# A change to a kernel

A Trainium2 kernel in Tile for eight cores. Each change is traced through the code before it is run; then its result is given, and at the end why.

## The inputs

From the reference program:

~~~python
kernel_name = 'mk_conv_attn_hybrid_d2_conv_nchw256_r2_53d833'
~~~

The reference program's inputs, by name, type and shape, before any split over the cores:

~~~text
x: bfloat16 [4, 128, 32, 32]
L0_conv_theta_w: bfloat16 [64, 128]
L0_conv_phi_w: bfloat16 [64, 128]
L0_conv_proj_w: bfloat16 [128, 128]
L1_attn_Wk: bfloat16 [128, 128]
L1_attn_bk: bfloat16 [128]
L1_attn_Wq: bfloat16 [128, 128]
L1_attn_bq: bfloat16 [128]
L1_attn_Wv: bfloat16 [128, 128]
L1_attn_bv: bfloat16 [128]
L1_ffn_Wg: bfloat16 [128, 8]
L1_ffn_bg: bfloat16 [8]
L1_ffn_W1: bfloat16 [8, 128, 512]
L1_ffn_b1: bfloat16 [8, 512]
L1_ffn_W2: bfloat16 [8, 512, 128]
L1_ffn_b2: bfloat16 [8, 128]
~~~

## The kernel

This version passes the check below.

~~~python
import contextlib
import numpy as np
from concourse import bass, mybir
from concourse.libnrt import get_dma_mask_from_physical, logical_to_physical_core_id
from concourse.replica_groups import get_hbm_peer
from concourse.masks import make_identity
F32 = mybir.dt.float32
BF = mybir.dt.bfloat16
U32 = mybir.dt.uint32
ACTF = mybir.ActivationFunctionType
OP = mybir.AluOpType
ET = mybir.EngineType
GROUPS = [list(range(8))]
RLO, RHI = 1e-25, 1e20
def input_shard_spec():
    return {"x": (("core_a", "core_b"), None, None, None)}
def kernel(tc, ins, outs):
    nc = tc.nc
    out = outs[0]
    x = ins["x"]
    E, H = 8, 512
    sc = float(1.0 / np.sqrt(128.0))
    with (
        tc.sbuf_pool(name="const", bufs=1) as cp,
        tc.sbuf_pool(name="work", bufs=4) as wp,
        tc.psum_pool(name="big", bufs=2) as pbig,
        tc.psum_pool(name="acc", bufs=2) as pacc,
        tc.psum_pool(name="misc", bufs=2) as pm,
    ):
        stack = contextlib.ExitStack()
        thw = cp.tile([64, 128], BF, name="thw")
        phw = cp.tile([64, 128], BF, name="phw")
        pjw = cp.tile([128, 128], BF, name="pjw")
        xf = cp.tile([128, 1024], BF, name="xf")
        xq = cp.tile([128, 514], BF, name="xq")
        xall = cp.tile([128, 8, 514], BF, name="xall")
        nhalf = cp.tile([128, 4], F32, name="nhalf")
        ones1 = cp.tile([128, 128], BF, name="ones1")
        bad = cp.tile([1, 1], mybir.dt.int32, name="bad")
        wqk = cp.tile([128, 2, 128], BF, name="wqk")
        wv = cp.tile([128, 128], BF, name="wv")
        bq = cp.tile([128, 1], BF, name="bq")
        bvb = cp.tile([128, 128], BF, name="bvb")
        w1 = cp.tile([128, E, H], BF, name="w1")
        w1b = cp.tile([128, E, H], BF, name="w1b")
        w1p = cp.tile([128, E, H], BF, name="w1p")
        w2 = cp.tile([128, E, 4, 128], BF, name="w2")
        wg = cp.tile([128, E], BF, name="wg")
        wgb = cp.tile([128, E], BF, name="wgb")
        wgp = cp.tile([128, E], BF, name="wgp")
        b2 = cp.tile([128, 128], BF, name="b2")
        ident = cp.tile([128, 128], BF, name="ident")
        warm = cp.tile([128, 512], BF, name="warm")
        eps = cp.tile([128, 1], F32, name="eps")
        iota8 = cp.tile([128, 8], F32, name="iota8")
        V0 = cp.tile([128, 8, 130], BF, name="V0")
        mine = cp.tile([128, 4, 258], BF, name="mine")
        theirs = cp.tile([128, 4, 258], BF, name="theirs")
        CH = [(0, 3), (3, 4)]
        everys = [cp.tile([128, 8, (b - a) * 128], BF, name=f"every{n}") for n, (a, b) in enumerate(CH)]
        nc.gpsimd.memset(b2[:], 0.0)
        nc.sync.dma_start(out=xf[:], in_=x.rearrange("b c h w -> (b c) (h w)"))
        nc.scalar.dma_start(out=phw[:], in_=ins["L0_conv_phi_w"][:, :])
        nc.sync.dma_start(out=thw[:], in_=ins["L0_conv_theta_w"][:, :])
        nc.scalar.dma_start(out=wqk[:, 0, :], in_=ins["L1_attn_Wq"][:, :])
        nc.scalar.preload_act_table_set("natural_log_exp_and_others")
        nc.sync.dma_start(out=pjw[:], in_=ins["L0_conv_proj_w"][:, :])
        nc.sync.dma_start(out=wqk[:, 1, :], in_=ins["L1_attn_Wk"][:, :])
        nc.sync.dma_start(out=bq[:], in_=ins["L1_attn_bq"].rearrange("(p o) -> p o", o=1))
        nc.sync.dma_start(out=wv[:], in_=ins["L1_attn_Wv"][:, :])
        nc.sync.dma_start(out=bvb[:], in_=ins["L1_attn_bv"].rearrange("(o d) -> o d", o=1).to_broadcast([128, 128]))
        w1d = ins["L1_ffn_W1"]
        nc.sync.dma_start(out=w1[:], in_=w1d.rearrange("e d h -> d e h"))
        nc.sync.dma_start(out=w1b[:], in_=w1d[:, 127:128, :].rearrange("e o h -> o e h").to_broadcast([128, E, H]))
        nc.sync.dma_start(out=w1p[127:128, :, :], in_=ins["L1_ffn_b1"].rearrange("(o e) h -> o e h", o=1))
        nc.sync.dma_start(out=wgp[127:128, :], in_=ins["L1_ffn_bg"].rearrange("(o e) -> o e", o=1))
        nc.sync.dma_start(out=wg[:], in_=ins["L1_ffn_Wg"][:, :])
        nc.sync.dma_start(out=wgb[:], in_=ins["L1_ffn_Wg"][127:128, :].to_broadcast([128, E]))
        nc.sync.dma_start(out=w2[:], in_=ins["L1_ffn_W2"].rearrange("e (p k) d -> p e k d", k=4))
        nc.sync.dma_start(out=b2[0:8, :], in_=ins["L1_ffn_b2"][:, :])
        xl2 = cp.tile([128, 4, 128], BF, name="xl2")
        nc.vector.memset(warm[:], 0.0)
        make_identity(nc, ident[:])
        nc.vector.memset(eps[:], 1e-5)
        nc.vector.memset(ones1[:], 1.0)
        nc.vector.memset(nhalf[:], -0.5)
        nc.vector.memset(V0[:, :, 128:130], 1.0)
        nc.vector.memset(mine[:, :, 256:258], 1.0)
        nc.gpsimd.iota(iota8[:], pattern=[[1, 8]], base=0, channel_multiplier=0, allow_small_or_imprecise_dtypes=True)
        nc.gpsimd.memset(xl2[:, :, 127:128], 1.0)
        def mm(o, l, r, start=True, stop=True):
            nc.tensor.matmul(o, l, r, start=start, stop=stop, skip_group_check=True)
        def acopy(o, i):
            nc.scalar.activation(out=o, in_=i, func=ACTF.Copy)
        vcopy = nc.vector.tensor_copy
        def mtile():
            return pm.tile([128, 512], F32, name="m")
        def big():
            return pbig.tile([128, 1024], F32, name="big")
        def pad(n):
            ps = big()
            for _ in range(n):
                mm(ps[:, 0:512], warm[:, 0:128], warm[:])
        def r3(ap, a):
            return ap.rearrange("p (a b) -> p a b", a=a)
        def fallback():
            kx = cp.tile([128, 8, 128], BF, name="f_k")
            kv1 = cp.tile([128, 8, 130], BF, name="f_v")
            fv0 = cp.tile([128, 8, 130], BF, name="f_v0")
            fb_ = cp.tile([128, 8, 128], F32, name="f_t1b")
            xb = cp.tile([128, 1024], BF, name="f_xb")
            pr = cp.tile([128, 1024], BF, name="f_p")
            pt = cp.tile([128, 8, 128], BF, name="f_pt")
            gq = cp.tile([128, 128], BF, name="f_g")
            xs = cp.tile([128, 128], BF, name="f_xs")
            xsT = cp.tile([128, 128], BF, name="f_xsT")
            ft = cp.tile([128, 128], F32, name="f_t")
            fx = cp.tile([128, 128], BF, name="f_x")
            fxT = cp.tile([128, 128], BF, name="f_xT")
            mx = cp.tile([128, 1], F32, name="f_mx")
            fl = cp.tile([128, 1], F32, name="f_l")
            fst = cp.tile([128, 6], F32, name="f_st")
            fmv = cp.tile([128, 2], F32, name="f_mv")
            frs = cp.tile([128, 1], F32, name="f_rs")
            fm8 = cp.tile([128, 8], F32, name="f_m8")
            fix = cp.tile([128, 8], U32, name="f_ix")
            fif = cp.tile([128, 8], F32, name="f_if")
            fp = cp.tile([128, 2], F32, name="f_pp")
            fw = cp.tile([128, 2, 8], F32, name="f_w")
            fwb = cp.tile([128, 8], BF, name="f_wb")
            fwT = cp.tile([8, 128], BF, name="f_wT")
            fh = cp.tile([128, 4, 128], BF, name="f_h")
            fo = cp.tile([128, 1024], BF, name="f_o")
            nc.vector.memset(fv0[:, :, 128:130], 1.0)
            nc.vector.memset(kv1[:, :, 128:130], 1.0)
            def attend(q, keys, vals, scale):
                ps = big()
                for h in range(2):
                    mm(ps[:, h * 512 : h * 512 + 512], q, keys[h])
                nc.vector.tensor_reduce(out=mx[:], in_=ps[:], axis=mybir.AxisListType.X, op=OP.max)
                nc.vector.tensor_scalar(out=mx[:], in0=mx[:], scalar1=-scale, scalar2=None, op0=OP.mult)
                nc.scalar.activation(out=pr[:], in_=ps[:], func=ACTF.Exp, scale=scale, bias=mx[:])
                for h in range(2):
                    pq = mtile()
                    for t in range(4):
                        o = (h * 4 + t) * 128
                        mm(pq[:, t * 128 : t * 128 + 128], pr[:, o : o + 128], ident[:])
                    vcopy(pt[:, h * 4 : h * 4 + 4, :], r3(pq[:], 4))
                po = pacc.tile([128, 512], F32, name="acc")
                for t in range(8):
                    mm(po[:, 0:129], pt[:, t, :], vals[:, t, 0:129], start=(t == 0), stop=(t == 7))
                nc.vector.reciprocal(out=fl[:], in_=po[:, 128:129])
                return po
            def norm(w):
                nc.vector.bn_stats(out=fst[:], in_=ft[:])
                nc.vector.bn_aggr(out=fmv[:], in_=fst[:])
                nc.scalar.activation(out=frs[:], in_=fmv[:, 1:2], func=ACTF.Ln, bias=eps[:])
                nc.scalar.activation(out=frs[:], in_=frs[:], func=ACTF.Exp, scale=-0.5)
                nc.vector.tensor_scalar(
                    out=fx[:, 0:w], in0=ft[:, 0:w], scalar1=fmv[:, 0:1], scalar2=frs[:], op0=OP.subtract, op1=OP.mult
                )
                if w == 127:
                    nc.vector.memset(fx[:, 127:128], 1.0)
                ps = mtile()
                mm(ps[:, 0:128], fx[:], ident[:])
                return ps
            with tc.For_i(0, 4, 1) as b:
                for hh in range(2):
                    vcopy(xb[:, hh * 512 : hh * 512 + 512], xall[:, bass.ds(b * 2 + hh, 1), 0:512])
                for h in range(2):
                    ps = mtile()
                    for t in range(4):
                        o = (h * 4 + t) * 128
                        mm(ps[:, t * 128 : t * 128 + 128], xb[:, o : o + 128], pjT[:])
                    vcopy(fv0[:, h * 4 : h * 4 + 4, 0:128], r3(ps[:], 4))
                with tc.For_i(0, 8, 1) as i:
                    vcopy(xs[:], xb[:, bass.ds(i * 128, 128)])
                    ps = mtile()
                    mm(ps[:, 0:128], Mt[:], xs[:])
                    vcopy(gq[:], ps[:, 0:128])
                    po = attend(gq[:], [xb[:, 0:512], xb[:, 512:1024]], fv0, 0.125)
                    ps = mtile()
                    mm(ps[:, 0:128], xs[:], ident[:])
                    vcopy(ft[:], ps[:, 0:128])
                    nc.vector.scalar_tensor_tensor(
                        out=ft[:], in0=po[:, 0:128], scalar=fl[:], in1=ft[:], op0=OP.mult, op1=OP.add
                    )
                    nc.vector.tensor_tensor(out=fb_[:, bass.ds(i, 1), :], in0=ft[:], in1=bvb[:], op=OP.add)
                    ps = norm(128)
                    vcopy(fxT[:], ps[:, 0:128])
                    vcopy(kx[:, bass.ds(i, 1), :], fxT[:])
                    ps = mtile()
                    mm(ps[:, 0:128], fxT[:], wv[:])
                    vcopy(kv1[:, bass.ds(i, 1), 0:128], ps[:, 0:128])
                with tc.For_i(0, 8, 1) as i:
                    vcopy(xs[:], kx[:, bass.ds(i, 1), :])
                    ps = mtile()
                    mm(ps[:, 0:128], AT[:], xs[:])
                    nc.vector.tensor_scalar(out=gq[:], in0=ps[:, 0:128], scalar1=gb[:], scalar2=None, op0=OP.add)
                    po = attend(gq[:], [kx[:, 0:4, :], kx[:, 4:8, :]], kv1, sc)
                    vcopy(ft[:], fb_[:, bass.ds(i, 1), :])
                    nc.vector.scalar_tensor_tensor(
                        out=ft[:], in0=po[:, 0:128], scalar=fl[:], in1=ft[:], op0=OP.mult, op1=OP.add
                    )
                    ps = norm(127)
                    vcopy(fxT[:], ps[:, 0:128])
                    lg = mtile()
                    mm(lg[:, 0:8], fxT[:], wgp[:])
                    nc.vector.max(out=fm8[:], in_=lg[:, 0:8])
                    nc.vector.max_index(out=fix[:], in_max=fm8[:], in_values=lg[:, 0:8])
                    vcopy(fif[:], fix[:])
                    nc.vector.tensor_tensor(out=fp[:, 0:1], in0=fm8[:, 0:1], in1=fm8[:, 1:2], op=OP.subtract)
                    nc.scalar.activation(out=fp[:, 0:1], in_=fp[:, 0:1], func=ACTF.Tanh, scale=0.5)
                    nc.vector.tensor_scalar(
                        out=fp[:, 1:2], in0=fp[:, 0:1], scalar1=-0.5, scalar2=0.5, op0=OP.mult, op1=OP.add
                    )
                    nc.vector.tensor_scalar(
                        out=fp[:, 0:1], in0=fp[:, 0:1], scalar1=0.5, scalar2=0.5, op0=OP.mult, op1=OP.add
                    )
                    for n in range(2):
                        nc.vector.tensor_scalar(
                            out=fw[:, n, :], in0=iota8[:], scalar1=fif[:, n : n + 1], scalar2=fp[:, n : n + 1],
                            op0=OP.is_equal, op1=OP.mult,
                        )
                    nc.vector.tensor_tensor(out=fw[:, 0, :], in0=fw[:, 0, :], in1=fw[:, 1, :], op=OP.add)
                    vcopy(fwb[:], fw[:, 0, :])
                    ps = mtile()
                    mm(ps[0:8, 0:128], fwb[:], ident[:])
                    vcopy(fwT[:], ps[0:8, 0:128])
                    for e in range(E):
                        ps = mtile()
                        for k in range(4):
                            mm(ps[:, k * 128 : k * 128 + 128], w1p[:, e, k:512:4], fxT[:])
                        nc.scalar.activation(out=fh[:], in_=r3(ps[:], 4), func=ACTF.Gelu)
                        py = pacc.tile([128, 512], F32, name="acc")
                        for k in range(4):
                            mm(py[:, 0:128], fh[:, k, :], w2[:, e, k, :], start=(k == 0), stop=(k == 3))
                        nc.vector.scalar_tensor_tensor(
                            out=ft[:], in0=py[:, 0:128], scalar=fw[:, 0, e : e + 1], in1=ft[:], op0=OP.mult, op1=OP.add
                        )
                    vcopy(fx[:], ft[:])
                    ps = mtile()
                    mm(ps[:, 0:128], b2[0:8, :], fwT[:], start=True, stop=False)
                    mm(ps[:, 0:128], fx[:], ident[:], start=False, stop=True)
                    vcopy(fo[:, bass.ds(i * 128, 128)], ps[:, 0:128])
                ob_ = out.rearrange("b c h w -> c b (h w)")
                for d0, s0, n in ((0, 0, 512), (640, 512, 384), (512, 896, 128)):
                    nc.sync.dma_start(out=ob_[:, bass.ds(b, 1), d0 : d0 + n], in_=fo[:, s0 : s0 + n])
        Mt = cp.tile([128, 128], BF, name="Mt")
        G0 = cp.tile([128, 512], BF, name="G0")
        pjT = cp.tile([128, 128], BF, name="pjT")
        xT = cp.tile([128, 4, 128], F32, name="xT")
        P0 = [cp.tile([128, 8, 128], BF, name=f"P0_{i}") for i in range(4)]
        rl = cp.tile([128, 8], F32, name="rl")
        mv1 = cp.tile([128, 4, 2], F32, name="mv1")
        mv2 = cp.tile([128, 4, 2], F32, name="mv2")
        rs1 = cp.tile([128, 4], F32, name="rs1")
        rs2 = cp.tile([128, 4], F32, name="rs2")
        lv2 = cp.tile([128, 4], F32, name="lv2")
        t1 = cp.tile([128, 4, 128], F32, name="t1")
        t1b = cp.tile([128, 4, 128], F32, name="t1b")
        t2 = cp.tile([128, 4, 128], F32, name="t2")
        xl1 = cp.tile([128, 4, 128], BF, name="xl1")
        G1 = cp.tile([128, 512], BF, name="G1")
        wT_ = cp.tile([128, 2, 128], BF, name="wqkT")
        AT = cp.tile([128, 128], BF, name="AT")
        gb = cp.tile([128, 1], F32, name="gb")
        P1 = cp.tile([128, 8, 512], BF, name="P1")
        xT2 = cp.tile([128, 4, 128], BF, name="xT2")
        st1 = cp.tile([128, 4, 6], F32, name="st1")
        st2 = cp.tile([128, 4, 6], F32, name="st2")
        wgt = cp.tile([128, 4, 8], F32, name="wgt")
        wb = cp.tile([128, 4, 128], BF, name="wb")
        nc.vector.memset(wb[:], 0.0)
        stack.enter_context(tc.manual_schedule(engines={ET.PE, ET.Activation, ET.DVE}))
        def rstd(mv, rs, a, b):
            lv = wp.tile([128, 4], F32, name="lv")
            nc.scalar.activation(out=lv[:, a:b], in_=mv[:, a:b, 1], func=ACTF.Ln, bias=eps[:])
            nc.scalar.activation(out=rs[:, a:b], in_=lv[:, a:b], func=ACTF.Exp, scale=-0.5)
        def normalize(t, mv, rs, dst, i, width):
            nc.vector.tensor_scalar(
                out=dst[:, i, 0:width], in0=t[:, i, 0:width], scalar1=mv[:, i, 0:1], scalar2=rs[:, i : i + 1],
                op0=OP.subtract, op1=OP.mult,
            )
        def recip(po, stage, i):
            c = stage * 4 + i
            nc.vector.reciprocal(out=rl[:, c : c + 1], in_=po[:, 128:129])
        def resid(po, stage, i, t_out, res):
            c = stage * 4 + i
            nc.vector.scalar_tensor_tensor(
                out=t_out[:, i, :], in0=po[:, 0:128], scalar=rl[:, c : c + 1], in1=res[:, i, :], op0=OP.mult, op1=OP.add
            )
        def stats(t, st, i):
            nc.vector.bn_stats(out=st[:, i, :], in_=t[:, i, :])
        def aggr(st, mv, i):
            nc.vector.bn_aggr(out=mv[:, i, :], in_=st[:, i, :])
        with tc.collective(replica_groups=GROUPS, shared_outs=[theirs[:]], sems=2) as cc:
            pid = nc.vector.partition_id()
            half = pid % 2
            for _ in range(6):
                ps = big()
                mm(ps[:, 0:512], warm[:, 0:128], warm[:])
            pMt = mtile()
            mm(pMt[:, 0:128], thw[:], phw[:])
            ps = big()
            mm(ps[:, 0:512], warm[:, 0:128], warm[:])
            vcopy(xq[:, 0:384], xf[:, bass.ds(half * 640, 384)])
            vcopy(Mt[:], pMt[:, 0:128])
            vcopy(xq[:, 384:512], xf[:, bass.ds(384 + half * 128, 128)])
            pG = mtile()
            mm(pG[:, 0:128], Mt[:], xq[:, 0:128])
            mm(pG[:, 128:512], Mt[:], xq[:, 128:512])
            vcopy(G0[:, 0:128], pG[:, 0:128])
            pPj = mtile()
            mm(pPj[:, 0:128], pjw[:], ident[:])
            vcopy(G0[:, 128:512], pG[:, 128:512])
            acopy(pjT[:], pPj[:, 0:128])
            def st0(i):
                ps = big()
                for t in range(8):
                    mm(ps[:, t * 128 : t * 128 + 128], xf[:, t * 128 : t * 128 + 128], G0[:, i * 128 : i * 128 + 128])
                nc.scalar.activation(out=P0[i][:], in_=r3(ps[:], 8), func=ACTF.Exp, scale=0.125)
            pos = {}
            def pv0(i):
                po = pacc.tile([128, 512], F32, name="acc")
                for t in range(8):
                    mm(po[:, 0:129], P0[i][:, t, :], V0[:, t, 0:129], start=(t == 0), stop=(t == 7))
                pos[i] = po
            def resid0(i):
                resid(pos[i], 0, i, t1, xT)
            def v0(j):
                ps = mtile()
                for i in range(4):
                    t = j * 4 + i
                    mm(ps[:, i * 128 : i * 128 + 128], xf[:, t * 128 : t * 128 + 128], pjT[:])
                vcopy(V0[:, j * 4 : j * 4 + 4, 0:128], r3(ps[:], 4))
            st0(0)
            v0(0)
            st0(1)
            v0(1)
            pX = mtile()
            for i in range(4):
                mm(pX[:, i * 128 : i * 128 + 128], xq[:, i * 128 : i * 128 + 128], ident[:])
            vcopy(xT[:], r3(pX[:], 4))
            st0(2)
            pv0(0)
            recip(pos[0], 0, 0)
            resid0(0)
            st0(3)
            pv0(1)
            stats(t1, st1, 0)
            aggr(st1, mv1, 0)
            recip(pos[1], 0, 1)
            ps = mtile()
            mm(ps[:, 0:128], wqk[:, 0, :], ident[:])
            mm(ps[:, 128:256], wqk[:, 1, :], ident[:])
            resid0(1)
            pv0(2)
            rstd(mv1, rs1, 0, 1)
            acopy(wT_[:], r3(ps[:, 0:256], 2))
            stats(t1, st1, 1)
            recip(pos[2], 0, 2)
            aggr(st1, mv1, 1)
            resid0(2)
            pv0(3)
            rstd(mv1, rs1, 1, 2)
            normalize(t1, mv1, rs1, xl1, 0, 128)
            stats(t1, st1, 2)
            recip(pos[3], 0, 3)
            ps = mtile()
            mm(ps[:, 0:128], wT_[:, 0, :], wT_[:, 1, :])
            mm(ps[:, 128:129], wT_[:, 1, :], bq[:])
            aggr(st1, mv1, 2)
            resid0(3)
            acopy(AT[:], ps[:, 0:128])
            acopy(gb[:], ps[:, 128:129])
            normalize(t1, mv1, rs1, xl1, 1, 128)
            stats(t1, st1, 3)
            aggr(st1, mv1, 3)
            def kv_a(i, cp_):
                ps = mtile()
                for u in range(2):
                    mm(ps[:, u * 128 : u * 128 + 128], xl1[:, i + u, :], ident[:])
                cp_(mine[:, i : i + 2, 0:128], r3(ps[:, 0:256], 2))
            def kv_b(i):
                ps = mtile()
                for u in range(2):
                    mm(ps[:, u * 128 : u * 128 + 128], mine[:, i + u, 0:128], wv[:])
                acopy(mine[:, i : i + 2, 128:256], r3(ps[:, 0:256], 2))
            def kv_g(i, g_dve):
                pg = pacc.tile([128, 512], F32, name="acc")
                mm(pg[:, 256:512], AT[:], mine[:, i : i + 2, 0:128])
                g = G1[:, i * 128 : i * 128 + 256]
                if g_dve:
                    nc.vector.tensor_scalar(out=g, in0=pg[:, 256:512], scalar1=gb[:], scalar2=None, op0=OP.add)
                else:
                    nc.scalar.activation(out=g, in_=pg[:, 256:512], func=ACTF.Identity, bias=gb[:])
            def exchange(a, b, sem, waits):
                for arm in tc.SwitchCoreId([ET.Pool], n=128):
                    peer = get_hbm_peer(arm.pa)
                    cc.remote_dma(
                        theirs[:, a:b, :], mine[:, a:b, :], remote_sem=cc.sems[sem],
                        pid=peer.peer_pid, routing_id=peer.peer_routing_id, dma_engine_mask=0xFFFF,
                    )
                    for wa, wb, ws in waits:
                        cc.wait_inc(cc.sems[ws], 16, acquire=[theirs[:, wa:wb, :]])
            kv_a(0, acopy)
            rstd(mv1, rs1, 2, 4)
            pad(1)
            kv_g(0, False)
            kv_b(0)
            exchange(0, 2, 0, [])
            pad(2)
            normalize(t1, mv1, rs1, xl1, 2, 128)
            normalize(t1, mv1, rs1, xl1, 3, 128)
            def kT(t):
                return (mine if t < 4 else theirs)[:, t % 4, 0:128]
            def vv(t):
                return (mine if t < 4 else theirs)[:, t % 4, 128:257]
            def s1(t0, q0, q1, nt=2):
                ps = big()
                n = (q1 - q0) * 128
                w = 1024 // nt
                for u in range(nt):
                    mm(ps[:, u * w : u * w + n], kT(t0 + u), G1[:, q0 * 128 : q1 * 128])
                nc.scalar.activation(
                    out=P1[:, t0 : t0 + nt, q0 * 128 : q1 * 128], in_=r3(ps[:], nt)[:, :, 0:n], func=ACTF.Exp, scale=sc
                )
            accs = []
            def pv1(q, ts):
                o = accs[0] if q == 0 else accs[1][:, (q - 1) * 160 : (q - 1) * 160 + 160]
                for t in ts:
                    mm(
                        o[:, 0:129], P1[:, t, q * 128 : q * 128 + 128], vv(t),
                        start=(t == 0 and q < 2), stop=(t == 7),
                    )
            def w1prime(e):
                nc.vector.tensor_tensor(out=w1p[0:127, e, :], in0=w1[0:127, e, :], in1=w1b[0:127, e, :], op=OP.subtract)
            kv_a(2, vcopy)
            s1(0, 0, 2)
            kv_g(2, True)
            kv_b(2)
            exchange(2, 4, 1, [(0, 2, 0), (2, 4, 1)])
            for i in range(4):
                nc.gpsimd.tensor_tensor(out=t1b[:, i, :], in0=t1[:, i, :], in1=bvb[:], op=OP.add)
            s1(0, 2, 4)
            s1(2, 0, 4)
            nc.vector.tensor_tensor(out=wgp[0:127, :], in0=wg[0:127, :], in1=wgb[0:127, :], op=OP.subtract)
            for e in range(6):
                w1prime(e)
            for q in range(2):
                accs.append(pacc.tile([128, 512], F32, name="acc"))
            s1(4, 0, 1, 4)
            pv1(0, range(0, 4))
            s1(4, 1, 4)
            pv1(0, range(4, 8))
            s1(6, 1, 4)
            for q in (1, 2, 3):
                pv1(q, range(0, 6))
            for q in (1, 2, 3):
                pv1(q, range(6, 8))
            pad(4)
        nc.scalar.preload_act_table_set("gelu_and_others")
        def rstd2(a, b):
            nc.gpsimd.tensor_tensor(out=rs2[:, a:b], in0=lv2[:, a:b], in1=nhalf[:, a:b], op=OP.pow)
        def veps(a, b):
            nc.vector.tensor_scalar(out=lv2[:, a:b], in0=mv2[:, a:b, 1], scalar1=1e-5, scalar2=None, op0=OP.add)
        ac3 = accs[1][:, 0:480].rearrange("p (a b) -> p a b", a=3)
        def resid2(q):
            resid(accs[0] if q == 0 else ac3[:, q - 1, :], 1, q, t2, t1b)
        recip(accs[0], 1, 0)
        resid2(0)
        stats(t2, st2, 0)
        aggr(st2, mv2, 0)
        veps(0, 1)
        rstd2(0, 1)
        w1prime(6)
        w1prime(7)
        for ev in everys:
            nc.gpsimd.memset(ev[:], 0.0)
        nc.gpsimd.memset(xall[:, :, 512:514], 1.0)
        nc.vector.memset(xq[:, 512:514], 1.0)
        cc = stack.enter_context(
            tc.collective(replica_groups=GROUPS, shared_outs=[xall[:]] + [ev[:] for ev in everys], sems=3, stream="gather")
        )
        def send_to_rank0(dst, src, sem, first):
            for arm in tc.SwitchCoreId([ET.Pool], n=128):
                r = arm.logical % 8
                tgts = {q: logical_to_physical_core_id(arm.logical - r + q) for q in range(8)}
                masks = {q: get_dma_mask_from_physical(tgts[q], tgts[0]) for q in range(1, 8)}
                if r == 0:
                    if first:
                        cc.wait_entry_barrier(synchronizes=[dst[:]])
                    nc.gpsimd.tensor_copy(dst[:, 0, :], src[:])
                    cc.wait_inc(sem, sum(m.bit_count() for m in masks.values()), acquire=[dst[:]])
                else:
                    cc.remote_dma(
                        dst[:, r, :], src[:], remote_sem=sem, pid=tgts[0] % 8, routing_id=arm.pa.rid,
                        dma_engine_mask=masks[r],
                    )
        clampd = cp.tile([128, 8], F32, name="clampd")
        def guard(step):
            if step == 0:
                nc.vector.tensor_scalar(out=clampd[:], in0=rl[:], scalar1=RLO, scalar2=RHI, op0=OP.max, op1=OP.min)
            elif step == 1:
                nc.vector.tensor_tensor(out=clampd[:], in0=clampd[:], in1=rl[:], op=OP.is_equal)
            else:
                nc.vector.tensor_reduce(out=xq[:, 512:513], in_=clampd[:], axis=mybir.AxisListType.X, op=OP.min)
                send_to_rank0(xall, xq, cc.sems[0], True)
        fm = cp.tile([128, 4], BF, name="fm")
        def flag_pool():
            f = xall[:, :, 512]
            nc.gpsimd.tensor_tensor(out=fm[:], in0=f[:, 0:4], in1=f[:, 4:8], op=OP.mult)
            nc.gpsimd.tensor_tensor(out=fm[:, 0:2], in0=fm[:, 0:2], in1=fm[:, 2:4], op=OP.mult)
            nc.gpsimd.tensor_tensor(out=fm[:, 0:1], in0=fm[:, 0:1], in1=fm[:, 1:2], op=OP.mult)
        def flag():
            pf = mtile()
            mm(pf[:, 0:1], ones1[:], fm[:, 0:1])
            nc.vector.tensor_scalar(out=bad[:], in0=pf[0:1, 0:1], scalar1=127.5, scalar2=None, op0=OP.is_lt)
        def tpose(q, n=1):
            ps = mtile()
            for i in range(n):
                mm(ps[:, i * 128 : i * 128 + 128], xl2[:, q + i, :], ident[:])
            vcopy(xT2[:, q : q + n, :], r3(ps[:, 0 : n * 128], n))
        hbs = {}
        def w1mm(u):
            q, e2 = divmod(u, 4)
            ps = big()
            for j in range(2):
                for k in range(4):
                    o = (j * 4 + k) * 128
                    mm(ps[:, o : o + 128], w1p[:, 2 * e2 + j, k:512:4], xT2[:, q, :])
            hb = wp.tile([128, 8, 128], BF, name="hb")
            step = 4 if u == 15 else 8
            for k in range(0, 8, step):
                nc.scalar.activation(
                    out=hb[:, k : k + step, :], in_=r3(ps[:, k * 128 : (k + step) * 128], step), func=ACTF.Gelu
                )
            hbs[u] = hb
        ob = cp.tile([128, 4, 128], BF, name="ob")
        obo = cp.tile([128, 4, 128], BF, name="obo")
        t2o = cp.tile([128, 4, 128], F32, name="t2o")
        oT = cp.tile([128, 512], BF, name="oT")
        def w2mm(u):
            q, e2 = divmod(u, 4)
            hb = hbs[u]
            pys = [pacc.tile([128, 512], F32, name="acc"), mtile() if u > 12 else pacc.tile([128, 512], F32, name="acc")]
            for j in range(2):
                for k in range(4):
                    mm(pys[j][:, 0:128], hb[:, j * 4 + k, :], w2[:, 2 * e2 + j, k, :], start=(k == 0), stop=(k == 3))
            for j, (t, o) in enumerate(((t2, ob), (t2o, obo))):
                e = 2 * e2 + j
                if e == 1:
                    nc.vector.tensor_scalar(
                        out=t2o[:, q, :], in0=pys[1][:, 0:128], scalar1=wgt[:, q, 1:2], scalar2=None, op0=OP.mult
                    )
                else:
                    nc.vector.scalar_tensor_tensor(
                        out=(o if e2 == 3 else t)[:, q, :], in0=pys[j][:, 0:128], scalar=wgt[:, q, e : e + 1],
                        in1=t[:, q, :], op0=OP.mult, op1=OP.add,
                    )
        wTt = cp.tile([128, 4, 128], BF, name="wT")
        GR = ((0, 1), (1, 4))
        gs = {}
        def gate_a(c):
            a, b = GR[c]
            n = b - a
            lg = mtile()
            for i in range(n):
                mm(lg[:, i * 8 : i * 8 + 8], xT2[:, a + i, :], wgp[:])
            m8 = cp.tile([128, n, 8], F32, name=f"m8{c}")
            ix = cp.tile([128, n, 8], U32, name=f"ix{c}")
            th = cp.tile([128, n], F32, name=f"th{c}")
            oh = cp.tile([128, 2, n, 8], F32, name=f"oh{c}")
            df = cp.tile([128, n, 8], F32, name=f"df{c}")
            sm = cp.tile([128, n, 8], F32, name=f"sm{c}")
            for i in range(n):
                nc.vector.max(out=m8[:, i, :], in_=lg[:, i * 8 : i * 8 + 8])
            nc.vector.tensor_tensor(out=th[:], in0=m8[:, :, 0], in1=m8[:, :, 1], op=OP.subtract)
            nc.scalar.activation(out=th[:], in_=th[:], func=ACTF.Tanh, scale=0.5)
            for i in range(n):
                nc.vector.max_index(out=ix[:, i, :], in_max=m8[:, i, :], in_values=lg[:, i * 8 : i * 8 + 8])
            gs[c] = (ix, th, oh, df, sm)
        def gate_b(c):
            ix, th, oh, df, sm = gs[c]
            n = GR[c][1] - GR[c][0]
            io = iota8[:].rearrange("p (o a) -> p o a", o=1).to_broadcast([128, n, 8])
            for k in range(2):
                nc.vector.tensor_tensor(
                    out=oh[:, k], in0=io, in1=ix[:, :, k : k + 1].to_broadcast([128, n, 8]), op=OP.is_equal
                )
            nc.vector.tensor_scalar(out=oh[:], in0=oh[:], scalar1=0.5, scalar2=None, op0=OP.mult)
            nc.vector.tensor_tensor(out=df[:], in0=oh[:, 0], in1=oh[:, 1], op=OP.subtract)
            nc.vector.tensor_tensor(out=sm[:], in0=oh[:, 0], in1=oh[:, 1], op=OP.add)
        def gate_c(c):
            ix, th, oh, df, sm = gs[c]
            a, b = GR[c]
            for i in range(b - a):
                nc.vector.scalar_tensor_tensor(
                    out=wgt[:, a + i, :], in0=df[:, i, :], scalar=th[:, i : i + 1], in1=sm[:, i, :],
                    op0=OP.mult, op1=OP.add,
                )
            nc.gpsimd.tensor_copy(wb[:, a:b, 0:8], wgt[:, a:b, :])
        def wtrans():
            ps = mtile()
            for i in range(4):
                mm(ps[:, i * 128 : i * 128 + 128], wb[:, i, :], ident[:])
            acopy(wTt[:], r3(ps[:], 4))
        outv = out.rearrange("b c h w -> c b (h w)")
        def finish(n):
            a, b = CH[n]
            w = (b - a) * 128
            ps = big() if n else mtile()
            for i in range(a, b):
                o = ps[:, (i - a) * 128 : (i - a) * 128 + 128]
                mm(o, b2[:], wTt[:, i, :], start=True, stop=False)
                mm(o, ob[:, i, :], ident[:], start=False, stop=False)
                mm(o, obo[:, i, :], ident[:], start=False, stop=True)
            src = oT[:, a * 128 : b * 128]
            vcopy(src, ps[:, 0:w])
            send_to_rank0(everys[n], src, cc.sems[1 + n], False)
            if n == 0:
                ev = everys[0][:].rearrange("p (b hh) f -> p b hh f", hh=2)
                for hh, o in ((0, 0), (1, 640)):
                    nc.sync.dma_start(out=outv[:, :, o : o + 384], in_=ev[:, :, hh, :])
            else:
                nc.sync.dma_start(
                    out=outv[:, :, 384:640], in_=everys[1][:].rearrange("p (b hh) f -> p b (hh f)", hh=2)
                )
        def norm2(q):
            normalize(t2, mv2, rs2, xl2, q, 127)
        norm2(0)
        nc.vector.reciprocal(out=rl[:, 5:8], in_=ac3[:, :, 128])
        tpose(0)
        resid2(1)
        w1mm(0)
        resid2(2)
        gate_a(0)
        w1mm(1)
        resid2(3)
        gate_b(0)
        for q in (1, 2, 3):
            stats(t2, st2, q)
        gate_c(0)
        for q in (1, 2, 3):
            aggr(st2, mv2, q)
        veps(1, 4)
        rstd2(1, 4)
        NU = 16
        for u in range(NU):
            if u + 2 < NU:
                w1mm(u + 2)
            if u == 12:
                finish(0)
            w2mm(u)
            if u == 0:
                for q in (1, 2, 3):
                    norm2(q)
            elif u == 1:
                tpose(1, 3)
            elif u == 2:
                gate_a(1)
            elif u == 3:
                gate_b(1)
                gate_c(1)
            elif u in (5, 6, 7):
                guard(u - 5)
            elif u == 9:
                wtrans()
            elif u == 10:
                flag_pool()
            elif u == 13:
                flag()
        finish(1)
        stack.close()
        isbad = nc.values_load(bad[0:1, 0:1], min_val=0, max_val=1)
        with tc.If(isbad != 0, preferred_fallthrough_block=False):
            fallback()
~~~

## The check

Each version is built for the chip and then run in the instruction-level simulator with its race detector on. The run must end, and the outputs must be finite and agree with the reference within bounds. A version can fail by a data race, a semaphore race, a deadlock, NaN or inf, wrong values, a read of memory that it has not written, or a refusal by the build. The simulator fills memory that was never written with NaN and refuses most reads of bytes that still belong to an earlier tile. Tile gives a tile its slot at its first write; tiles of one tag take their slots in the order in which the code first writes them, while other ready work may be reordered; a deadlock over slots is found when the kernel is built.

## Change 1, to the kernel above

~~~diff
--- before.py
+++ after.py
@@ -277,8 +277,8 @@
             lv = wp.tile([128, 4], F32, name="lv")
             nc.scalar.activation(out=lv[:, a:b], in_=mv[:, a:b, 1], func=ACTF.Ln, bias=eps[:])
             nc.scalar.activation(out=rs[:, a:b], in_=lv[:, a:b], func=ACTF.Exp, scale=-0.5)
-        def normalize(t, mv, rs, dst, i, width):
-            nc.vector.tensor_scalar(
+        def normalize(t, mv, rs, dst, i, width, eng=nc.vector):
+            eng.tensor_scalar(
                 out=dst[:, i, 0:width], in0=t[:, i, 0:width], scalar1=mv[:, i, 0:1], scalar2=rs[:, i : i + 1],
                 op0=OP.subtract, op1=OP.mult,
             )
@@ -364,17 +364,17 @@
             resid0(2)
             pv0(3)
             rstd(mv1, rs1, 1, 2)
-            normalize(t1, mv1, rs1, xl1, 0, 128)
+            normalize(t1, mv1, rs1, xl1, 0, 128, nc.gpsimd)
+            normalize(t1, mv1, rs1, xl1, 1, 128, nc.gpsimd)
+            recip(pos[3], 0, 3)
             stats(t1, st1, 2)
-            recip(pos[3], 0, 3)
             ps = mtile()
             mm(ps[:, 0:128], wT_[:, 0, :], wT_[:, 1, :])
             mm(ps[:, 128:129], wT_[:, 1, :], bq[:])
+            resid0(3)
             aggr(st1, mv1, 2)
-            resid0(3)
             acopy(AT[:], ps[:, 0:128])
             acopy(gb[:], ps[:, 128:129])
-            normalize(t1, mv1, rs1, xl1, 1, 128)
             stats(t1, st1, 3)
             aggr(st1, mv1, 3)
             def kv_a(i, cp_):
@@ -404,8 +404,8 @@
                     )
                     for wa, wb, ws in waits:
                         cc.wait_inc(cc.sems[ws], 16, acquire=[theirs[:, wa:wb, :]])
-            kv_a(0, acopy)
             rstd(mv1, rs1, 2, 4)
+            kv_a(0, vcopy)
             pad(1)
             kv_g(0, False)
             kv_b(0)
@@ -440,11 +440,11 @@
             s1(0, 0, 2)
             kv_g(2, True)
             kv_b(2)
+            s1(2, 0, 2)
             exchange(2, 4, 1, [(0, 2, 0), (2, 4, 1)])
             for i in range(4):
                 nc.gpsimd.tensor_tensor(out=t1b[:, i, :], in0=t1[:, i, :], in1=bvb[:], op=OP.add)
-            s1(0, 2, 4)
-            s1(2, 0, 4)
+            s1(0, 2, 4, 4)
             nc.vector.tensor_tensor(out=wgp[0:127, :], in0=wg[0:127, :], in1=wgb[0:127, :], op=OP.subtract)
             for e in range(6):
                 w1prime(e)
@@ -562,45 +562,47 @@
         wTt = cp.tile([128, 4, 128], BF, name="wT")
         GR = ((0, 1), (1, 4))
         gs = {}
-        def gate_a(c):
+        def gate(c):
             a, b = GR[c]
             n = b - a
             lg = mtile()
-            for i in range(n):
-                mm(lg[:, i * 8 : i * 8 + 8], xT2[:, a + i, :], wgp[:])
             m8 = cp.tile([128, n, 8], F32, name=f"m8{c}")
             ix = cp.tile([128, n, 8], U32, name=f"ix{c}")
             th = cp.tile([128, n], F32, name=f"th{c}")
             oh = cp.tile([128, 2, n, 8], F32, name=f"oh{c}")
             df = cp.tile([128, n, 8], F32, name=f"df{c}")
             sm = cp.tile([128, n, 8], F32, name=f"sm{c}")
-            for i in range(n):
+            io = iota8[:].rearrange("p (o a) -> p o a", o=1).to_broadcast([128, n, 8])
+            def logits():
+                for i in range(n):
+                    mm(lg[:, i * 8 : i * 8 + 8], xT2[:, a + i, :], wgp[:])
+            def mx(i):
                 nc.vector.max(out=m8[:, i, :], in_=lg[:, i * 8 : i * 8 + 8])
-            nc.vector.tensor_tensor(out=th[:], in0=m8[:, :, 0], in1=m8[:, :, 1], op=OP.subtract)
-            nc.scalar.activation(out=th[:], in_=th[:], func=ACTF.Tanh, scale=0.5)
-            for i in range(n):
+            def mi(i):
                 nc.vector.max_index(out=ix[:, i, :], in_max=m8[:, i, :], in_values=lg[:, i * 8 : i * 8 + 8])
-            gs[c] = (ix, th, oh, df, sm)
-        def gate_b(c):
-            ix, th, oh, df, sm = gs[c]
-            n = GR[c][1] - GR[c][0]
-            io = iota8[:].rearrange("p (o a) -> p o a", o=1).to_broadcast([128, n, 8])
-            for k in range(2):
+            def diff():
+                nc.vector.tensor_tensor(out=th[:], in0=m8[:, :, 0], in1=m8[:, :, 1], op=OP.subtract)
+                nc.scalar.activation(out=th[:], in_=th[:], func=ACTF.Tanh, scale=0.5)
+            def onehot(k):
                 nc.vector.tensor_tensor(
                     out=oh[:, k], in0=io, in1=ix[:, :, k : k + 1].to_broadcast([128, n, 8]), op=OP.is_equal
                 )
-            nc.vector.tensor_scalar(out=oh[:], in0=oh[:], scalar1=0.5, scalar2=None, op0=OP.mult)
-            nc.vector.tensor_tensor(out=df[:], in0=oh[:, 0], in1=oh[:, 1], op=OP.subtract)
-            nc.vector.tensor_tensor(out=sm[:], in0=oh[:, 0], in1=oh[:, 1], op=OP.add)
-        def gate_c(c):
-            ix, th, oh, df, sm = gs[c]
-            a, b = GR[c]
-            for i in range(b - a):
-                nc.vector.scalar_tensor_tensor(
-                    out=wgt[:, a + i, :], in0=df[:, i, :], scalar=th[:, i : i + 1], in1=sm[:, i, :],
-                    op0=OP.mult, op1=OP.add,
-                )
-            nc.gpsimd.tensor_copy(wb[:, a:b, 0:8], wgt[:, a:b, :])
+            def halve():
+                nc.vector.tensor_scalar(out=oh[:], in0=oh[:], scalar1=0.5, scalar2=None, op0=OP.mult)
+            def parts():
+                nc.vector.tensor_tensor(out=df[:], in0=oh[:, 0], in1=oh[:, 1], op=OP.subtract)
+                nc.vector.tensor_tensor(out=sm[:], in0=oh[:, 0], in1=oh[:, 1], op=OP.add)
+            def weights():
+                for i in range(n):
+                    nc.vector.scalar_tensor_tensor(
+                        out=wgt[:, a + i, :], in0=df[:, i, :], scalar=th[:, i : i + 1], in1=sm[:, i, :],
+                        op0=OP.mult, op1=OP.add,
+                    )
+                nc.gpsimd.tensor_copy(wb[:, a:b, 0:8], wgt[:, a:b, :])
+            return (
+                [logits] + [lambda i=i: mx(i) for i in range(n)] + [diff] + [lambda i=i: mi(i) for i in range(n)]
+                + [lambda k=k: onehot(k) for k in range(2)] + [halve, parts, weights]
+            )
         def wtrans():
             ps = mtile()
             for i in range(4):
@@ -629,23 +631,27 @@
                 )
         def norm2(q):
             normalize(t2, mv2, rs2, xl2, q, 127)
+        def weave(*lists):
+            for i in range(max(len(l) for l in lists)):
+                for l in lists:
+                    if i < len(l):
+                        l[i]()
         norm2(0)
         nc.vector.reciprocal(out=rl[:, 5:8], in_=ac3[:, :, 128])
+        resid2(1)
         tpose(0)
-        resid2(1)
+        g0 = gate(0)
+        g0[0]()
         w1mm(0)
+        w1mm(1)
         resid2(2)
-        gate_a(0)
-        w1mm(1)
         resid2(3)
-        gate_b(0)
-        for q in (1, 2, 3):
-            stats(t2, st2, q)
-        gate_c(0)
-        for q in (1, 2, 3):
-            aggr(st2, mv2, q)
-        veps(1, 4)
-        rstd2(1, 4)
+        weave(
+            g0[1:],
+            [lambda q=q: stats(t2, st2, q) for q in (1, 2, 3)]
+            + [lambda q=q: aggr(st2, mv2, q) for q in (1, 2, 3)]
+            + [lambda: veps(1, 4), lambda: rstd2(1, 4)],
+        )
         NU = 16
         for u in range(NU):
             if u + 2 < NU:
@@ -659,10 +665,12 @@
             elif u == 1:
                 tpose(1, 3)
             elif u == 2:
-                gate_a(1)
+                g1 = gate(1)
+                for f in g1[:8]:
+                    f()
             elif u == 3:
-                gate_b(1)
-                gate_c(1)
+                for f in g1[8:]:
+                    f()
             elif u in (5, 6, 7):
                 guard(u - 5)
             elif u == 9:
~~~

### Trace

1. Hunks in order.
   - `normalize` gains `eng=nc.vector`.
   - Stage 0 tail: `normalize` of rows 0 and 1 goes to `nc.gpsimd`; row 1 moves up; `recip(pos[3], 0, 3)` and `resid0(3)` move ahead of `stats(...2)` and `aggr(...2)`.
   - `rstd(mv1, rs1, 2, 4)` now precedes `kv_a(0, ...)`, whose copy goes from ScalarE to VectorE.
   - Scores: `s1(0, 2, 4)` and `s1(2, 0, 4)` become `s1(2, 0, 2)` before the second exchange and `s1(0, 2, 4, 4)` after it (tag `big`, buffer `P1`).
   - `gate_a/b/c` become one `gate(c)` returning a list of closures (tag `m`, tiles `m8/ix/th/oh/df/sm`).
   - `weave` is added; the order around `w1mm(0)`, `w1mm(1)`, `tpose(0)` and `resid2` changes.
   - The loop calls `g1[:8]` at u=2 and `g1[8:]` at u=3.

2. Is the GpSimd normalize legal? Operands are `t1[:, i, 0:128]` (F32), `mv1[:, i, 0:1]`, `rs1[:, i:i+1]` (F32 `[128,1]`) and output `xl1` (BF). All come from `cp`, which is SBUF. The Trainium skill's PSUM page bars GpSimd from PSUM; none of these is there. The op is an elementwise subtract and multiply on each partition, with no cross-partition read.

3. Are its inputs written first? Row 0: `rstd(mv1, rs1, 0, 1)` stands earlier, after `aggr(st1, mv1, 0)`. Row 1: `aggr(st1, mv1, 1)` and `rstd(mv1, rs1, 1, 2)` are both above the new call. `t1` row 1 comes from `resid0(1)`. The consumer, the matmul in `kv_a(0)` on `xl1[:, 0]` and `xl1[:, 1]`, is traced after both writes, so Tile puts a cross-engine wait there.

4. Can Pool, which is outside `manual_schedule`, reorder itself into a cycle? The first Pool `exchange(0, 2, 0, [])` reads `mine[:, 0:2]`, which depends on `kv_a(0)` and so on both Pool normalizes; it cannot go ahead of them. The second exchange needs `mine[:, 2:4]`, whose rows use VectorE normalizes of rows 2 and 3. The `t1b` adds read `t1` and `bvb` only. No Pool wait sits ahead of something it needs.

5. VectorE order in the tail: `recip(pos[3])` waits for `pv0(3)`. Does `pv0(3)` wait on something later on VectorE? The fourth `acc` tile reuses the slot of `pos[1]`, whose last reader `resid0(1)` is far earlier. `resid0(3)` then reads `rl[:, 3]`, written by that recip, and `xT`. `stats(t1, st1, 3)` still follows `resid0(3)`, and `aggr(st1, mv1, 2)` still follows `stats(t1, st1, 2)`.

6. `rstd(mv1, rs1, 2, 4)` on ScalarE waits for `aggr(...3)` on VectorE. VectorE then runs the `kv_a(0)` copy into `mine[:, 0:2, 0:128]`, waiting on TensorE, which waits on Pool, which waits on ScalarE's `rstd(…, 1, 2)`, which is already ahead. After it ScalarE runs the Identity in `kv_g(0, False)`, fed by that VectorE copy. The chain runs forward only. The `m` tiles are the AT tile, `kv_a`, `kv_b`; `kv_b` takes the AT tile's slot, whose readers `acopy(AT...)` and `acopy(gb...)` are earlier on ScalarE. This is acyclic.

7. Score coverage. `s1(0,0,2)`: t 0–1, columns 0:256. `s1(2,0,2)`: t 2–3, columns 0:256. `s1(0,2,4,4)`: t 0–3, columns 256:512. Together these are t 0–3 by 512 columns, exactly the former coverage; `pv1` finds no unwritten `P1`.

8. Shapes with nt=4: n=256, w=1024//4=256; output columns are 0:256, 256:512, 512:768, 768:1024. Each is 1 KiB and inside one 2 KiB bank. `r3(ps[:], 4)[:, :, 0:256]` is `[128,4,256]`, matching `P1[:, 0:4, 256:512]`. With nt=2, w=512 and n=256; the columns left unread (256:512 and 768:1024) are excluded by `[:, :, 0:n]`.
   Two matmuls with `start=True` share a bank: the second clears the first's bits. The skill's PSUM page says bits, not data, are cleared, and neither group accumulates further, so the values remain.

9. Inputs for these: `s1(2, 0, 2)` reads `mine[:, 2:4, 0:128]` from `kv_a(2, vcopy)` and `G1[:, 0:256]` from `kv_g(0)`. `s1(0,2,4,4)` reads `G1[:, 256:512]` from `kv_g(2, True)`, i*128=256 up to 512. Each is traced earlier. Neither touches `theirs`, so moving one across the exchange adds no remote dependence.

10. Gate lists. For c=0, n=1: logits, mx, diff, mi, two onehots, halve, parts, weights: 9 entries; `g0[1:]` has 8. The other woven list has 3+3+2=8. Round 0: mx and `stats` q=1. Round 1: diff and `stats` q=2. Round 2: mi and `stats` q=3. Round 3: onehot 0 and `aggr` q=1. Round 5: halve and `aggr` q=3. Round 6: parts and `veps(1, 4)`. Round 7: weights and `rstd2(1, 4)`. Every producer is earlier in its own list: `ix` before onehot, both onehots before halve, `df/sm` before weights, `mv2` rows 1–3 before `veps`.
   For c=1, n=3: 1+3+1+3=8 entries up to the last mi; `[8:]` is onehot 0, onehot 1, halve, parts, weights. The slice falls on the old a/b border. Lambdas bind `i=i`, `k=k`, `q=q`; `a`, `n`, `lg` are not rebound inside `gate`.

11. Does a held `lg` block the `m` slots? `tpose(0)` takes one, logits the other, both written immediately. The next `m` tile is `tpose(1, 3)` at u=1, after `lg`'s reads in rounds 0 and 2; it takes the slot of `tpose(0)`. At u=2 the new `lg` takes the old one's slot. No slot waits on a later read.

12. Does the moved `w1mm(1)` jam with the tanh? ScalarE now runs Gelu u=0, Gelu u=1, then Tanh. The Gelus need `big` tiles from TensorE, which need `xT2[:, 0]` (VectorE copy in `tpose(0)`) and `w1p` experts 0–3, all earlier. VectorE stalls at `weights` for the tanh, but nothing before the tanh waits for VectorE beyond `tpose(0)`. Two `hb` tiles fit in `work` with bufs=4, and two `big` tiles in its two slots.

13. `resid2(1)` moved before `tpose(0)` still follows the reciprocal into `rl[:, 5:8]`. `resid2(2)` and `resid2(3)` precede the woven `stats`, and are the last `accs[1]` readers before `w2mm(0)` wants `acc` slots. At u=0, `norm2(q)` reads `rs2[:, 1:4]`, written by the round 7 `rstd2`. `wb` rows are filled by both `weights` before `wtrans()` at u=9. The gate's tile shapes and names are as before, so SBUF use does not grow.

14. Weighing: no fault found. The riskiest new accesses are Pool's writes of `xl1[:, 0:2]`, ordered by the dependence into `kv_a(0, vcopy)`, and the packed `s1(0, 2, 4, 4)`, closed by `w = 1024 // nt` with n=256. The residual doubt is an unseen builder rule for `tensor_scalar` on Pool. The forecast is a pass.

Verdict before the run: it passes the check (chance of passing: 88 in 100).

### Result

The version passed the check.

## Why change 1 passed

A near version read memory that it had not written, or went out of bounds:

~~~text
concourse.bass_interp.WorkerFailure: Worker process crashed during simulation: 1 (exit code 1), 2 (exit code 1), 3 (exit code 1), 4 (exit code 1), 5 (exit code 1), 6 (exit code 1), 7 (exit code 1), 8 (exit code 1)
Worker 1 raised RuntimeError: Attempt to read data for sbuf tensor wgt_197 (id: 63) accessed memory that's uninitialized
(The other workers' errors are in this exception's `raised`, and on stderr.)
~~~

From that version to this one:

~~~diff
--- before.py
+++ after.py
@@ -667,10 +667,7 @@
             elif u == 2:
                 g1 = gate(1)
-                for f in g1[:5]:
+                for f in g1[:8]:
                     f()
             elif u == 3:
-                for f in g1[5:8]:
-                    f()
-            elif u == 4:
                 for f in g1[8:]:
                     f()
~~~

The easiest place to break is the moment `weights` runs for rows 1 to 3. `w2mm(u)` uses `q, e2 = divmod(u, 4)`, so u=0 to 3 read `wgt[:, 0, ...]` and u=4 is the first trip to read row 1, through `scalar=wgt[:, q, e : e + 1]` and `scalar1=wgt[:, q, 1:2]`. Only the last closure of `gate(1)` writes rows 1 to 3. In each trip `w2mm(u)` stands before the `elif` chain.

`gate(1)` holds 13 closures. Here `g1[:8]` runs at u=2, and `g1[8:]` (two `onehot`, `halve`, `parts`, `weights`) runs at u=3, after `w2mm(3)` and before `w2mm(4)`. The read therefore follows the write in program order and Tile makes it wait.

The near version ran `g1[8:]` under `elif u == 4:`, after `w2mm(4)` was already traced. That read had no earlier writer to depend on, and row 1 of `wgt` had never been written. The message names `wgt_197` as uninitialized; it names no instruction, but the code leaves one place. Only `w2mm` and the `tensor_copy` into `wb` read `wgt`; that copy follows its own writes, row 0 is written before the loop, and rows 2 and 3 are first read at u=8 and u=12. The read is therefore a scalar read of `w2mm(4)` at `q` = 1. The rule comes from the message, from the check's NaN-filled memory, and from the trip order in the code.

The trace in hindsight. The forecast was right. Step 10 came nearest: it put `onehot 0, onehot 1, halve, parts, weights` in `g1[8:]` on the old border, which keeps the weights at u=3. It never set that trip against `w2mm(4)`, the first reader of row 1. Step 13 checked `wb` before `wtrans()` but not `wgt` before `w2mm`, and step 14 named two other accesses as riskiest.



The doubt in step 14 rested on an unseen builder rule for `tensor_scalar` on Pool. The passing build settles it for the build; a chip was not run.

To carry over. When a producer is cut into closures and spread over the trips of a software-pipelined loop, find the first trip whose consumer reads each row it writes, and check whether the producer's slice runs before or after the consumer inside that trip.
